# Two max-aggregating graph convolutions, then edge attention with a segmented softmax

A Trainium2 kernel in raw Bass, and a series of changes to it. Each change is traced through the code, then its result is given.

The kernel walks the edges and nodes in `G` groups, first through an edge network in chunks, then through two convolutions, then through an attention pass. Each engine runs its own software pipeline through `each`, which unrolls the first and last steps and puts the middle in a loop of two groups per trip. The pool engine gathers and scatters rows, the scalar engine copies indices and applies activations, the tensor engine transposes and multiplies into eight PSUM banks, and the vector engine does sums, scans and normalisation. Many buffers have two halves chosen by `parity`, and the steps of a group are counted on semaphores through `wait` and `wait_fill`.

## The inputs

The reference program's inputs, by name, type and shape:

~~~text
x: float32 [50000, 64]
src: int32 [25000]
dst: int32 [25000]
edge_attr_2: float32 [25000, 2]
edge_attr_3: float32 [25000, 3]
L0_gnn_W1: float32 [25, 64, 64]
L0_gnn_root1: float32 [64, 64]
L0_gnn_bias1: float32 [64]
L0_gnn_W2: float32 [25, 64, 64]
L0_gnn_root2: float32 [64, 64]
L0_gnn_bias2: float32 [64]
L1_gnn_Wd1: float32 [3, 64]
L1_gnn_bd1: float32 [64]
L1_gnn_g1: float32 [64]
L1_gnn_b1: float32 [64]
L1_gnn_Wd2: float32 [64, 64]
L1_gnn_bd2: float32 [64]
L1_gnn_g2: float32 [64]
L1_gnn_b2: float32 [64]
L1_gnn_W1: float32 [64, 64]
L1_gnn_W2: float32 [64, 64]
L1_gnn_W3: float32 [64, 64]
~~~

## The kernel

This version passes the check below. Parts that the changes do not touch are left out, as marked.

~~~python
from contextlib import ExitStack
import concourse.bass as bass
from concourse import mybir
F32 = mybir.dt.float32
BF16 = mybir.dt.bfloat16
I32 = mybir.dt.int32
ALU = mybir.AluOpType
ACT = mybir.ActivationFunctionType
AX = mybir.AxisListType.X
P = 128
C = 64
K = 5
TPG = 4
EG = TPG * P
NPP = 8
NG = P * NPP
KC = 3
KO = K * C
ARENA = 12800
RESTART = -(2.0 ** 127)
SKIP = 1000000.0
EPS = 1e-5
class Group:
    def __init__(self, h, off):
        self.h, self.off = h, off
    def __add__(self, d):
        return Group(self.h, self.off + d)
    def __sub__(self, d):
        return Group(self.h, self.off - d)
    @property
    def parity(self):
        return self.off % 2
    def times(self, per, plus=0):
        if self.h is None:
            return per * self.off + plus
        return self.h * (2 * per) + (per * self.off + plus)
# ... lines 37 to 40 left out
    def within(self, n):
        return self.h is not None or 0 <= self.off < n
class Steps:
    def __init__(self, sem, names):
        self.sem, self.names = sem, names.split()
# ... lines 46 to 50 left out
def wait(eng, steps, g, name=None):
    value = steps.at(g, name)
    if not isinstance(value, int) or value > 0:
        eng.wait_ge(steps.sem, value)
def wait_fill(eng, sems, g, per):
    value = g.uses(per)
    if not isinstance(value, int) or value > 0:
        eng.wait_ge(sems[g.parity], value)
def build(nc, a, out):
    E = a["src"].shape[0]
    N = a["x"].shape[0]
    EGROUPS = -(-E // EG)
    NGROUPS = -(-N // NG)
    assert EGROUPS == NGROUPS and EGROUPS % 2 == 1
    G = EGROUPS
    TILES = G * TPG
    MT = 2 * TPG
    MG = -(-TILES // MT)
    TAILP = (N - (NGROUPS - 1) * NG) // NPP
# ... lines 70 to 72 left out
    REST = E % P
    with ExitStack() as ctx:
        def sb(name, shape, dt=F32):
            return ctx.enter_context(nc.sbuf_tensor(name, shape, dt))
        def sem(name):
            return ctx.enter_context(nc.semaphore(name))
        def pair(name):
            return [sem(name + "_even"), sem(name + "_odd")]
        def steps(name, names):
            return Steps(sem(name), names)
        def signals(prefix, names):
            return {n: steps(f"{prefix}_{n}", n) for n in names.split()}
        T1 = nc.dram_tensor("T1", (2 * N, C), F32, kind="Internal").ap()
        T2 = nc.dram_tensor("T2", (2 * N, C), F32, kind="Internal").ap()
        restart_d = nc.dram_tensor("restart_d", (TILES * P,), BF16, kind="Internal").ap()
# ... lines 88 to 109 left out
        DT = sb("DT", [P, MG * MT // 2, P])
# ... lines 111 to 113 left out
            def __init__(self, start=0):
                self.at = start
# ... lines 116 to 166 left out
        V = conv_mem.take([P, TPG, K * C])
        ZT = [conv_mem.take([P, KC, P]) for _ in (0, 1)]
        Z = [conv_mem.take([P, TPG, KC * P]) for _ in (0, 1)]
# ... lines 170 to 177 left out
        XT = [att_mem.take([P, EG]) for _ in (0, 1)]
# ... lines 179 to 187 left out
        PREP = 7
        COLS = len(turns) + 2 * K * 4
        ROW_LOADS = 16 * 19
        WEIGHTS = 16 * (2 * (K + 3) + 2 * MT + 8 + 1 + 2 * len(mcol))
        bank = [ctx.enter_context(nc.psum_tensor(f"bank{i}", [P, 512], F32)) for i in range(8)]
# ... lines 193 to 206 left out
        def each(eng, step, before, after, n=G, ahead=2):
            first = 3
            pairs = (n - ahead - first) // 2
            for g in range(-before, first):
                step(Group(None, g))
            with eng.Fori(0, pairs) as h:
                step(Group(h, first))
                step(Group(h, first + 1))
            for g in range(first + 2 * pairs, n + after):
                step(Group(None, g))
        def tiles_of(t, g):
            return t[:, bass.ds(g.times(TPG), TPG)]
        def half_of(g):
            return slice(g.parity * TPG, g.parity * TPG + TPG)
# ... lines 221 to 224 left out
        def end_of(eng, steps_, n=G):
            eng.wait_ge(steps_.sem, n * len(steps_.names))
        NEWTON = "seed " + " ".join(f"n{i}{c}" for i in range(3) for c in "abc")
# ... lines 228 to 251 left out
        def scatter_done(eng, s):
            for par in (0, 1):
                eng.wait_ge(s["scattered"][par], 16 * TPG * ((G + 1 - par) // 2))
        def node_stores_done(eng, s, per):
            for par in (0, 1):
                eng.wait_ge(s["nstore"][par], per * ((G + 1 - par) // 2))
        @block.sync
        def _(sp):
# ... lines 260 to 294 left out
            ZP = 80
            for T in (T1, T2):
                sp.dma_start(T.rearrange("(p r two) c -> two p r c", p=ZP, two=2)[1],
                             zero[0:ZP, :].unsqueeze(1).broadcast_to([ZP, N // ZP, C])).then_inc(s_zero, 16)
            def node_rows(view, g):
                if g.h is None and g.off == NGROUPS - 1:
# ... lines 301 to 304 left out
            def step1(g):
                if (g + 2).within(G):
# ... lines 307 to 309 left out
                    rows, p = node_rows(a["x"], n)
                    sp.dma_start(nx[n.parity][0:p], rows).then_inc(s["nload"][n.parity], 16)
                if g.within(G):
                    wait(sp, s["out"], g, "out")
# ... lines 314 to 320 left out
            def step2(g):
                if (g + 1).within(G):
                    n = g + 1
                    wait(sp, t["xn"], n - 2)
                    sp.sem_inc(sp_gate, 1)
                    wait(sp, t["out"], n - 2, "acc")
                    sp.sem_inc(sp_gate, 1)
                    rows, p = node_rows(T1n, n)
                    sp.dma_start(nt[n.parity][0:p], rows).then_inc(t["nload"][n.parity], 16)
                    rows, p = node_rows(a["x"], n)
                    sp.dma_start(nx[n.parity][0:p], rows).then_inc(t["nload"][n.parity], 16)
                if (g - 1).within(G):
                    n = g - 1
# ... lines 334 to 341 left out
        def _(pool):
            pool.memset(ident[:, :], 0.0).then_inc(s_id, 1)
            pool.wait_ge(s_id, 1)
            pool.affine_select(out=ident[:, :], in_=ident[:, :], compare_op=ALU.not_equal, fill=1.0, base=0,
                               pattern=[[-1, P]], channel_multiplier=1).then_inc(s_id, 1)
            half_bound = pool.to_reg(2 * N - 1)
            out_bound = pool.to_reg(N - 1)
            def gather(g, s, table, width, sets):
                for k in range(sets):
                    for j in range(TPG):
                        pool.indirect_dma_start(
                            out=gath[g.parity][:, j, k, 0:width], out_offset=None, in_=table,
                            in_offset=bass.IndirectOffsetOnAxis(gidx[g.parity][:, k * TPG + j:k * TPG + j + 1], 0),
                        ).then_inc(s["gathered"][g.parity], 16)
            def scatter(g, s, table, bound):
                for j in range(TPG):
                    pool.indirect_dma_start(
                        out=table,
                        out_offset=bass.IndirectOffsetOnAxis(sidx[g.parity][:, j:j + 1], 0),
                        in_=srow[g.parity][:, j, :], in_offset=None, bounds_check=bound, oob_is_err=False,
                    ).then_inc(s["scattered"][g.parity], 16)
            def conv(s, table, width, target, read, ahead):
                def step(g):
                    if (g + ahead).within(G):
                        n = g + ahead
                        wait(pool, s["gidx"], n)
                        wait(pool, s[read], n - 2)
                        pool.sem_inc(pool_gate, 1)
                        gather(n, s, table, width, 1)
                    if (g - 1).within(G):
                        n = g - 1
                        if n.h is None and n.off == 0:
                            pool.wait_ge(s_zero, 32)
                        wait(pool, s["sidx"], n)
                        wait(pool, s["row"], n)
                        pool.sem_inc(pool_gate, 1)
                        scatter(n, s, target, half_bound)
                each(pool, step, ahead, 1, ahead=ahead)
            conv(cs[1], a["x"], C, T1, "ecen", 3)
            scatter_done(pool, cs[1])
            node_stores_done(pool, cs[1], 16)
            conv(cs[2], T1n, 2 * C, T2, "h", 2)
            scatter_done(pool, cs[2])
            node_stores_done(pool, cs[2], 32)
            def step(g):
                if (g + 2).within(G):
                    n = g + 2
                    wait(pool, at["gidx"], n, "dst")
                    wait(pool, at["x1"], n - 2, "src")
                    pool.sem_inc(pool_gate, 1)
                    gather(n, at, T2n, 2 * C, 2)
                if (g - 1).within(G):
                    n = g - 1
                    wait(pool, at["sidx"], n)
                    wait(pool, at["fin"], n, "out")
                    pool.sem_inc(pool_gate, 1)
                    scatter(n, at, out, out_bound)
            each(pool, step, 2, 1)
            scatter_done(pool, at)
        @block.scalar
        def _(act):
            act.wait_ge(s_mem, 7)
            for i in (0, 1):
                W = a[f"L0_gnn_W{i + 1}"]
                for k0 in range(K):
                    lo = C * (k0 % 2)
                    act.dma_start(Wk[i][lo:lo + C, k0 // 2],
                                  W.rearrange("(k1 k0) i o -> k0 i k1 o", k0=K)[k0]).then_inc(s_w, 16)
                for q in (0, 1):
                    act.dma_start(root[i][C * q:C * q + C, C * q:C * q + C], a[f"L0_gnn_root{i + 1}"])\
                        .then_inc(s_w, 16)
                act.dma_start(bias[i][:, :], a[f"L0_gnn_bias{i + 1}"].rearrange("(a c) -> a c", a=1)
                              .broadcast_to([P, C])).then_inc(s_w, 16)
            for j in range(MT):
                act.dma_start(Wd1[4 * j:4 * j + 3, j, :], a["L1_gnn_Wd1"]).then_inc(s_w, 16)
                act.dma_start(Wd1[4 * j + 3:4 * j + 4, j, :], a["L1_gnn_bd1"].rearrange("(a c) -> a c", a=1))\
                    .then_inc(s_w, 16)
            for q in (0, 1):
                act.dma_start(Wd2[C * q:C * q + C, q, :], a["L1_gnn_Wd2"]).then_inc(s_w, 16)
                act.dma_start(Wqk[0:C, q, :], a["L1_gnn_W1"]).then_inc(s_w, 16)
                act.dma_start(Wqk[C:P, q, :], a["L1_gnn_W2"]).then_inc(s_w, 16)
                act.dma_start(Wv[C:P, q, :], a["L1_gnn_W3"]).then_inc(s_w, 16)
                for n, t in mcol.items():
                    act.dma_start(t[C * q:C * q + C, :], a[f"L1_gnn_{n}"].rearrange("(c a) -> c a", a=1))\
# ... lines 426 to 428 left out
            act.wait_ge(s_w, WEIGHTS)
            nc.scalar.mul(Wqk[C:P, :, :], Wqk[C:P, :, :], -1.0).then_inc(s_neg, 1)
            act.wait_ge(s_col, COLS)
            def step(g):
                if (g + 2).within(MG):
                    e = g + 2
                    wait(act, m1["turn"], e - 2)
                    act.activation(e3s[e.parity][:, :].rearrange("p (t c) -> p t c", c=4),
                                   E3x[:, bass.ds(e.times(MT), MT), :], ACT.Copy).then_inc(m1["copy"].sem, 1)
                if (g + 1).within(MG):
                    e = g + 1
                    wait(act, m1["turn"], e)
                    wait(act, m1["product"], e - 2)
                    act.activation(e3T[e.parity], bank[e.parity][0:4 * MT, 0:P], ACT.Copy)\
                        .then_inc(m1["turned"].sem, 1)
                if g.within(MG):
                    wait(act, m1["keep"], g)
                    wait(act, m1["var"], g - 2)
                    act.activation(mq[g.parity][:, :, :], mc[:, bass.ds(g.times(MT), MT), :], ACT.Square)\
                        .then_inc(m1["square"].sem, 1)
# ... lines 449 to 451 left out
            def step(g):
                if (g + 1).within(MG):
                    e = g + 1
                    wait(act, m2["turn"], e)
                    wait(act, m2["product"], e - 2)
                    act.activation(mg[e.parity], bank[e.parity][:, :], ACT.Gelu, scale=mcol["g1"][:, :],
                                   bias=mcol["b1"][:, :]).then_inc(m2["gelu"].sem, 1)
                if g.within(MG):
                    wait(act, m2["keep"], g)
                    wait(act, m2["var"], g - 2)
                    act.activation(mq[g.parity][:, :, :], mc[:, bass.ds(g.times(MT), MT), :], ACT.Square)\
                        .then_inc(m2["square"].sem, 1)
# ... lines 464 to 466 left out
            def step(g):
                wait(act, m3["turn"], g)
                act.activation(DT[:, bass.ds(g.times(MT // 2), MT // 2), :],
                               bank[4 + g.parity][:, :].rearrange("p (t e) -> p t e", e=P), ACT.Gelu,
                               scale=mcol["g2"][:, :], bias=mcol["b2"][:, :]).then_inc(m3["gelu"].sem, 1)
            each(act, step, 0, 0, MG)
            def conv(n):
                s = cs[n]
                ahead = 3 if n == 1 else 2
                def step(g):
                    if (g + ahead).within(G):
                        e = g + ahead
                        wait_fill(act, s["gathered"], e - 2, 16 * TPG)
                        act.activation(gidx[e.parity][:, 0:TPG], tiles_of(srcI, e), ACT.Copy)\
                            .then_inc(s["gidx"].sem, 1)
                    if (g - 1).within(G):
                        e = g - 1
                        wait_fill(act, s["scattered"], e - 2, 16 * TPG)
                        act.activation(sidx[e.parity][:, :], tiles_of(halfI, e), ACT.Copy)\
                            .then_inc(s["sidx"].sem, 1)
                    for j in range(TPG):
                        if g.within(G):
                            if j == 3:
                                wait(act, s["npe"], g, "nt")
                                act.activation(nhT[:, :], bank[6][:, :], ACT.Relu).then_inc(s["nts"].sem, 1)
                            wait(act, s["pe"], g, f"t{j}")
                            act.activation(ZT[j % 2][:, :, :], bank[j % 2][:, 0:KC * P], ACT.Relu)\
                                .then_inc(s["zt"].sem, 1)
                    if n == 1 and (g + 2).within(G):
                        wait(act, s["ecen"], g + 2)
                        wait(act, s["evar"], g + 1)
                        act.activation(lnq[:, 0:TPG, :], lnc[:, half_of(g), :], ACT.Square)\
                            .then_inc(s["esq"].sem, 1)
                    if n == 1 and (g + 1).within(G):
                        wait(act, s["ncen"], g + 1)
                        wait(act, s["nvar"], g)
                        act.activation(nq[:, :, :], nln[:, :, :], ACT.Square).then_inc(s["nsq"].sem, 1)
                    if (g - 1).within(G):
                        e = g - 1
                        wait(act, s["at"], e)
                        act.activation(srow[e.parity][:, :, :], bank[5][:, 0:TPG * C], ACT.Copy)\
                            .then_inc(s["row"].sem, 1)
                each(act, step, ahead, 1, ahead=ahead)
            conv(1)
            conv(2)
            def step(g):
                if (g + 2).within(G):
                    e = g + 2
                    wait_fill(act, at["gathered"], e - 2, 32 * TPG)
                    for k, t in ((0, srcI), (1, dstI)):
                        act.activation(gidx[e.parity][:, k * TPG:(k + 1) * TPG], tiles_of(t, e), ACT.Copy)\
                            .then_inc(at["gidx"].sem, 1)
                if (g - 1).within(G):
                    e = g - 1
                    wait_fill(act, at["scattered"], e - 2, 16 * TPG)
                    act.activation(sidx[e.parity][:, :], tiles_of(outI, e), ACT.Copy).then_inc(at["sidx"].sem, 1)
                if (g + 1).within(G):
                    wait(act, at["cen"], g + 1)
                    wait(act, at["var"], g)
                    act.activation(lnq[:, :, :], lnc[:, :, :], ACT.Square).then_inc(at["sq"].sem, 1)
                if g.within(G):
                    wait(act, at["s1"], g, "lm")
                    wait(act, at["s2"], g - 1, "scan")
                    act.activation(pp[:, :], lm[:, :], ACT.Exp).then_inc(at["exp"].sem, 1)
                    wait(act, at["s1"], g, "cut")
                    act.activation(d0[:, :], dm[:, :], ACT.Exp).then_inc(at["exp"].sem, 1)
                if (g + 1).within(G):
                    e = g + 1
                    wait(act, at["xt"], e)
                    wait(act, at["q"], e - 2, "q2")
                    act.activation(XT[e.parity][:, :], bank[e.parity][:, :], ACT.Relu).then_inc(at["xts"].sem, 1)
            each(act, step, 2, 1)
        @block.tensor
        def _(pe):
            pe.wait_ge(s_id, 2)
            pe.wait_ge(s_prep, PREP)
            for n, (v, _) in enumerate(turns):
                if n >= 8:
                    pe.wait_ge(s_col, n - 7)
                pe.transpose(bank[n % 8][:, 0:P], v, ident[:, :]).then_inc(s_tr, 1)
            pe.wait_ge(s_w, WEIGHTS)
            pe.wait_ge(s_neg, 1)
            pe.wait_ge(s_col, COLS)
            pe.wait_ge(s_wc, 9)
            def step(g):
                if (g + 1).within(MG):
                    e = g + 1
                    wait(pe, m1["copy"], e)
                    wait(pe, m1["turned"], e - 2)
                    pe.sem_inc(pe_gate, 1)
                    pe.transpose(bank[e.parity][0:4 * MT, 0:P], e3s[e.parity][:, :], ident[:, :])\
                        .then_inc(m1["turn"].sem, 1)
                if g.within(MG):
                    wait(pe, m1["turned"], g)
                    wait(pe, m1["keep"], g - 2)
                    pe.sem_inc(pe_gate, 1)
                    pe.matmul(bank[2 + g.parity][:, :], e3T[g.parity], Wd1[:, :, :].rearrange("k t c -> k (t c)"),
                              start=True, stop=True).then_inc(m1["product"].sem, 1)
            each(pe, step, 1, 0, MG)
            def turn_chunk(g, s, b):
                wait(pe, s["norm"], g)
                wait(pe, s["gelu"], g - 2)
                for q in range(MT // 2):
                    tr = pe.transpose(bank[b + g.parity][:, q * P:q * P + P], mx[g.parity][:, q * P:q * P + P],
                                      ident[:, :])
                tr.then_inc(s["turn"].sem, 1)
            def step(g):
                if (g + 1).within(MG):
                    turn_chunk(g + 1, m2, 0)
                if g.within(MG):
                    wait(pe, m2["gelu"], g)
                    wait(pe, m2["keep"], g - 2)
                    for q in range(MT // 2):
                        mm = pe.matmul(bank[2 + g.parity][:, q * P:q * P + P], mg[g.parity][:, q * P:q * P + P],
                                       Wd2[:, :, :].rearrange("k t c -> k (t c)"), start=True, stop=True)
                    mm.then_inc(m2["product"].sem, 1)
            each(pe, step, 1, 0, MG)
            each(pe, lambda g: turn_chunk(g, m3, 4), 0, 0, MG)
            def conv(n):
                s = cs[n]
                def turn_z(g, j):
# ... lines 588 to 592 left out
                    for c in range(KC):
                        tr = pe.transpose(bank[j % 2][:, c * P:c * P + P], Z[g.parity][:, j, c * P:c * P + P],
                                          ident[:, :])
                    tr.then_inc(s["pe"].sem, 1)
                def product(g, j):
                    wait(pe, s["zt"], g, f"zt{j}")
# ... lines 599 to 602 left out
                    for c in range(KC):
                        mm = pe.matmul(bank[2 + j % 2][:, 0:KO], ZT[j % 2][:, c, :],
                                       Wk[n - 1][:, c].rearrange("p k o -> p (k o)"),
                                       start=(c == 0), stop=(c == KC - 1))
                    mm.then_inc(s["pe"].sem, 1)
                def step(g):
                    if g.within(G):
                        turn_z(g, 0)
                        turn_z(g, 1)
                        product(g, 0)
                    if (g - 1).within(G):
                        e = g - 1
                        wait(pe, s["comb"], e, "msg")
                        wait(pe, s["agg"], e - 1)
                        pe.sem_inc(pe_gate, 1)
                        for j in range(TPG):
                            tr = pe.transpose(bank[4][0:C, j * P:j * P + P], msg[:, j, :], ident[:, :])
                        tr.then_inc(s["mt"].sem, 1)
                    if g.within(G):
                        turn_z(g, 2)
                        product(g, 1)
                        wait(pe, s["xn"], g)
                        wait(pe, s["nts"], g - 1)
                        pe.sem_inc(pe_gate, 1)
                        for q in range(4):
                            tr = pe.transpose(bank[6][:, q * P:q * P + P],
                                              nh[:, 2 * q:2 * q + 2, :].rearrange("p t c -> p (t c)"), ident[:, :])
                        tr.then_inc(s["npe"].sem, 1)
                        turn_z(g, 3)
                        product(g, 2)
                        wait(pe, s["nts"], g)
                        wait(pe, s["out"], g - 1, "out" if n == 1 else "acc")
                        for q in range(4):
                            mm = pe.matmul(bank[7][:, q * P:q * P + P], nhT[:, q * P:q * P + P], root[n - 1][:, :],
                                           start=True, stop=True)
                        mm.then_inc(s["npe"].sem, 1)
                        product(g, 3)
                    if (g - 1).within(G):
                        e = g - 1
                        wait(pe, s["agg"], e)
                        wait(pe, s["row"], e - 1)
                        pe.sem_inc(pe_gate, 1)
                        for j in range(TPG):
                            tr = pe.transpose(bank[5][:, j * C:j * C + C], agg[e.parity][:, j * P:j * P + P],
                                              ident[0:C, 0:C])
                        tr.then_inc(s["at"].sem, 1)
                each(pe, step, 0, 1)
            conv(1)
            conv(2)
            def step(g):
                if (g - 1).within(G):
                    e = g - 1
                    wait(pe, at["s2"], e, "scan")
                    wait(pe, at["fin"], e - 2, "y")
                    for j in range(TPG):
                        tr = pe.transpose(bank[6 + e.parity][:, j * P:j * P + P], sums[e.parity][:, j * P:j * P + P],
                                          ident[:, :])
                    tr.then_inc(at["rt"].sem, 1)
                if (g + 1).within(G):
                    e = g + 1
                    wait(pe, at["xn"], e)
                    wait(pe, at["xts"], e - 2)
                    pe.sem_inc(pe_gate, 1)
                    for j in range(TPG):
                        tr = pe.transpose(bank[e.parity][:, j * P:j * P + P],
                                          xn[:, j], ident[:, :])
                    tr.then_inc(at["xt"].sem, 1)
                    wait(pe, at["xts"], e)
                    for b, W, reader, name in ((2, Wqk, "s1", "step"), (4, Wv, "s2", "pv")):
                        wait(pe, at[reader], e - 2, name)
                        pe.matmul(bank[b + e.parity][:, :], W[:, :, :].rearrange("p t c -> p (t c)"),
                                  XT[e.parity][:, :], start=True, stop=False, skip_group_check=True)
                        for j in (0, 1):
                            mm = pe.matmul(bank[b + e.parity].rearrange("p (t h e) -> p h t e", h=2, e=P)[:, j],
                                           spread[:, j, :], DT[:, bass.ds(e.times(TPG // 2), TPG // 2), :],
                                           start=False, stop=(j == 1), skip_group_check=True)
                        mm.then_inc(at["q"].sem, 1)
            each(pe, step, 1, 1)
        @block.vector
        def _(dve):
            V_ = nc.vector
            V_.memset(rows_i[:, 0], 0).then_inc(s_mem, 1)
            V_.memset(rows_i[:, 1], int(SKIP)).then_inc(s_mem, 1)
            V_.memset(rows_i[:, 2:4], -1).then_inc(s_mem, 1)
            V_.memset(ea2[:, :, :], 0.0).then_inc(s_mem, 1)
            V_.memset(ea3[:, :, :], 0.0).then_inc(s_mem, 1)
            for t in (Wk[0][C:P, KC - 1], Wk[1][C:P, KC - 1], root[0][:, :], root[1][:, :],
                      Wd1[:, :, :], Wd2[:, :, :], Wv[:, :, :], spread[:, :, :]):
                V_.memset(t, 0.0)
            V_.memset(E3x[:, :, :], 1.0).then_inc(s_mem, 1)
            V_.memset(zero[:, :], 0.0).then_inc(s_mem, 1)
            n = 0
            def prep(ins):
                nonlocal n
                ins.then_inc(s_prep, 1)
                n += 1
# ... lines 699 to 733 left out
            for w, p, b in ((Wd1, 4 * MT, MT), (Wd2, P, 2), (bd2, P, 1)):
                total, mean = wsum[0:p, 0, 0:b], wsum[0:p, 1, 0:b]
                V_.tensor_reduce(total, w[:, :, :], AX, ALU.add).then_inc(s_wc, 1)
                dve.wait_ge(s_wc, n + 1)
                V_.tensor_scalar(mean, total, -1.0 / C, None, ALU.mult).then_inc(s_wc, 1)
                dve.wait_ge(s_wc, n + 2)
                V_.tensor_tensor(w[:, :, :], w[:, :, :], mean.unsqueeze(2).broadcast_to([p, b, C]), ALU.add)\
# ... lines 741 to 748 left out
            def chunk_of(t, g):
                return t[:, bass.ds(g.times(MT), MT), :]
# ... lines 751 to 756 left out
            def roots(s, n):
                end_of(dve, s["var"], MG)
                V_.tensor_scalar(mst[:, 1, :], mst[:, 0, :], 1.0 / C, EPS, ALU.mult, ALU.add).then_inc(s_mvar, 1)
                dve.wait_ge(s_mroot, n)
                V_.reciprocal(mst[:, 1, :], mst[:, 2, :]).then_inc(s_mem, 1)
                dve.wait_ge(s_mem, 7 + n)
            def norm(g, s):
                wait(dve, s["turn"], g - 2)
                V_.tensor_tensor(as_chunk(mx[g.parity]), chunk_of(mc, g),
                                 mst[:, 1, bass.ds(g.times(MT), MT)].unsqueeze(2).broadcast_to([P, MT, C]),
                                 ALU.mult).then_inc(s["norm"].sem, 1)
            def step(g):
                if g.within(MG):
                    wait(dve, m1["product"], g)
                    V_.tensor_copy(chunk_of(mc, g), as_chunk(bank[2 + g.parity][:, :]))\
                        .then_inc(m1["keep"].sem, 1)
                if (g - 1).within(MG):
                    var(g - 1, m1)
# ... lines 775 to 777 left out
            def step(g):
                if (g + 1).within(MG):
                    norm(g + 1, m2)
                if g.within(MG):
                    wait(dve, m2["product"], g)
                    V_.tensor_tensor(chunk_of(mc, g), as_chunk(bank[2 + g.parity][:, :]),
                                     bd2[:, :, :].broadcast_to([P, MT, C]), ALU.add).then_inc(m2["keep"].sem, 1)
                if (g - 1).within(MG):
                    var(g - 1, m2)
# ... lines 787 to 808 left out
            def conv(n):
# ... lines 810 to 812 left out
                def scaled(g):
                    wait(dve, s["norm"], g, last_newton)
                    wait(dve, s["z"], g - 1, "z3")
                    V_.tensor_tensor(a0r[:, :, :], tiles_of(A0, g),
                                     jy[:, 0:TPG].unsqueeze(2).broadcast_to([P, TPG, K]), ALU.mult)\
                        .then_inc(s["a0r"].sem, 1)
                def sum_ends(g):
                    wait_fill(dve, s["gathered"], g, 16 * TPG)
                    wait(dve, s["z"], g - 2, "z3")
                    V_.tensor_tensor(lnc[:, half_of(g), :], gath[g.parity][:, :, 0, 0:C],
                                     gath[g.parity][:, :, 0, C:2 * C], ALU.add).then_inc(s["h"].sem, 1)
                def spread_z(g, j):
# ... lines 825 to 832 left out
                    V_.tensor_tensor(Z[g.parity][:, j, 0:KO].rearrange("p (k c) -> p k c", c=C),
                                     lnc[:, i:i + 1, :].broadcast_to([P, K, C]),
                                     w.unsqueeze(2).broadcast_to([P, K, C]), ALU.mult).then_inc(s["z"].sem, 1)
                def scan(g):
                    wait(dve, s["mt"], g)
                    wait(dve, s["at"], g - 2)
                    wait(dve, s["agg"], g - 1)
                    V_.tensor_tensor_scan(agg[g.parity][:, :], restart[0:C, bass.ds(g.times(EG), EG)],
                                          bank[4][0:C, :], agg[1 - g.parity][:, EG - 1:EG], ALU.add, ALU.max)\
                        .then_inc(s["agg"].sem, 1)
                def weigh(g, j):
                    wait(dve, s["pe"], g, f"m{j}")
                    wait(dve, s["comb"], g - 1, "msg")
                    V_.tensor_tensor(V[:, j].rearrange("p (k o) -> p k o", o=C),
                                     bank[2 + j % 2][:, 0:KO].rearrange("p (k o) -> p k o", o=C),
                                     A1[:, bass.ds(g.times(TPG, j), 1), :].rearrange("p t k -> p (t k)")
                                     .unsqueeze(2).broadcast_to([P, K, C]), ALU.mult).then_inc(s["comb"].sem, 1)
                def add_knots(g):
                    wait(dve, s["comb"], g, "v3")
                    wait(dve, s["mt"], g - 1)
                    V_.tensor_reduce(msg[:, :, :], V.rearrange("p j (k o) -> p j o k", o=C), AX, ALU.add)\
                        .then_inc(s["comb"].sem, 1)
                def node_in(g):
                    if n == 1:
                        wait(dve, s["norm"], g + 1, last_newton)
                        wait(dve, s["npe"], g - 1, "nt")
                        V_.tensor_tensor(nh[:, :, :], nln[:, :, :],
                                         jy[:, TPG:].unsqueeze(2).broadcast_to([P, NPP, C]), ALU.mult)\
                            .then_inc(s["xn"].sem, 1)
                    else:
                        wait_fill(dve, s["nload"], g, 32)
                        wait(dve, s["npe"], g - 1, "nt")
                        V_.tensor_tensor(nh[:, :, :], nt[g.parity][:, :, 0:C], nt[g.parity][:, :, C:2 * C], ALU.add)\
                            .then_inc(s["xn"].sem, 1)
                def node_out(g):
                    wait(dve, s["npe"], g, "nr")
                    wait_fill(dve, s["nstore"], g - 2, 16 if n == 1 else 32)
                    r = bank[7][:, :].rearrange("p (t c) -> p t c", c=C)
                    o = no[g.parity][:, :, :]
                    if n == 2:
                        V_.tensor_tensor(o, r, nx[g.parity][:, :, :], ALU.add).then_inc(s["out"].sem, 1)
                        wait(dve, s["out"], g, "acc")
                        r = o
                    V_.tensor_tensor(o, r, bias[n - 1][:, :].unsqueeze(1).broadcast_to([P, NPP, C]), ALU.add)\
                        .then_inc(s["out"].sem, 1)
                def sums(g):
                    wait(dve, s["norm"], g - 1, "eps")
                    if g.within(G):
                        wait_fill(dve, s["gathered"], g, 16 * TPG)
                        V_.tensor_reduce(jsum[:, 0:TPG], gath[g.parity][:, :, 0, 0:C], AX, ALU.add)\
                            .then_inc(s["esum"].sem, 1)
                    if (g - 1).within(G):
                        wait_fill(dve, s["nload"], g - 1, 16)
                        V_.tensor_reduce(jsum[:, TPG:], nx[1 - g.parity][:, :, :], AX, ALU.add)\
                            .then_inc(s["nsum"].sem, 1)
                def mean(g):
                    if g.within(G):
                        wait(dve, s["esum"], g)
                    if (g - 1).within(G):
                        wait(dve, s["nsum"], g - 1)
                    wait(dve, s["ecen"], g - 1)
                    wait(dve, s["ncen"], g - 2)
                    V_.tensor_scalar(jmean, jsum, -1.0 / C, None, ALU.mult).then_inc(s["norm"].sem, 1)
                def centre_rows(g):
                    wait(dve, s["norm"], g, "mean")
                    if g.within(G):
                        wait(dve, s["z"], g - 2, "z3")
# ... lines 900 to 902 left out
                    if (g - 1).within(G):
                        wait(dve, s["xn"], g - 2)
                        V_.tensor_tensor(nln[:, :, :], nx[1 - g.parity][:, :, :],
                                         jmean[:, TPG:].unsqueeze(2).broadcast_to([P, NPP, C]), ALU.add)\
# ... lines 907 to 914 left out
                def plus_eps(g):
                    if g.within(G):
                        wait(dve, s["evar"], g)
                    if (g - 1).within(G):
                        wait(dve, s["nvar"], g - 1)
                    V_.tensor_scalar(jv, jsum, 1.0 / C, EPS, ALU.mult, ALU.add).then_inc(s["norm"].sem, 1)
                def step(g):
                    now, ahead = g.within(G), (g + 1).within(G)
                    e = g + 2
                    stats = n == 1 and (e.within(G) or ahead)
                    def refine(*names):
                        if stats:
                            for k in names:
                                newton(s["norm"], e, k, jv, jy, jt)
                    if now:
                        node_in(g)
                    if ahead:
                        if n == 1:
                            scaled(g + 1)
                        else:
                            sum_ends(g + 1)
                    if now:
                        weigh(g, 0)
                    if stats:
                        sums(e)
                    if ahead:
                        spread_z(g + 1, 0)
                    if stats:
                        mean(e)
                    if (g - 1).within(G):
                        scan(g - 1)
                    if now:
                        weigh(g, 1)
                    if stats:
                        centre_rows(e)
                    if ahead:
                        spread_z(g + 1, 1)
                    if now:
                        weigh(g, 2)
                    if ahead:
                        spread_z(g + 1, 2)
                    if stats:
                        variances(e)
                    if ahead:
                        spread_z(g + 1, 3)
                    if stats:
                        plus_eps(e)
                    if now:
                        weigh(g, 3)
                    refine("seed", "n0a")
                    if now:
                        add_knots(g)
                    refine("n0b", "n0c")
                    if now:
                        node_out(g)
                    refine("n1a", "n1b", "n1c", "n2a", "n2b", "n2c")
# ... lines 971 to 973 left out
            V_.memset(mb[1][:, EG:EG + 1], 0.0).then_inc(s_mem, 1)
            V_.memset(sums[1][:, EG - 1:EG], 0.0).then_inc(s_mem, 1)
            dve.wait_ge(s_mem, 13)
            s1, s2, fin, nm = at["s1"], at["s2"], at["fin"], at["norm"]
            asum, amean, av, ay, a_t = (lns[:, k, :] for k in range(5))
            def x1_ends(g):
                wait_fill(dve, at["gathered"], g, 32 * TPG)
                X = x1[g.parity].rearrange("p (t e) c -> p t e c", e=2)
                wait(dve, fin, g - 2, "out")
                for slot, k in ((0, 1), (1, 0)):
                    V_.tensor_tensor(X[:, :, slot, :], gath[g.parity][:, :, k, 0:C], gath[g.parity][:, :, k, C:2 * C],
                                     ALU.add).then_inc(at["x1"].sem, 1)
            def centre_ends(g):
                wait(dve, at["x1"], g, "src")
                wait(dve, nm, g - 1, "eps")
                V_.tensor_reduce(asum, x1[g.parity], AX, ALU.add).then_inc(at["sum"].sem, 1)
                wait(dve, at["sum"], g)
                V_.tensor_scalar(amean, asum, -1.0 / C, None, ALU.mult).then_inc(nm.sem, 1)
                wait(dve, nm, g, "mean")
                wait(dve, at["xn"], g - 1)
                V_.tensor_tensor(lnc[:, :, :], x1[g.parity], amean.unsqueeze(2).broadcast_to([P, 2 * TPG, C]),
                                 ALU.add).then_inc(at["cen"].sem, 1)
# ... lines 996 to 998 left out
            def plus_eps(g):
                wait(dve, at["var"], g)
                V_.tensor_scalar(av, asum, 1.0 / C, EPS, ALU.mult, ALU.add).then_inc(nm.sem, 1)
            def normalise(g):
                wait(dve, nm, g, "n2c")
                wait(dve, at["xt"], g - 1)
                V_.tensor_tensor(xn.rearrange("p t (e c) -> p (t e) c", e=2), lnc[:, :, :],
                                 ay.unsqueeze(2).broadcast_to([P, 2 * TPG, C]), ALU.mult).then_inc(at["xn"].sem, 1)
            def cut_of(g):
                return restart[:, bass.ds(g.times(EG), EG)]
            def running_max(g):
                mx, before = mb[g.parity], mb[1 - g.parity]
                wait(dve, s1, g - 1, "step")
                V_.tensor_copy(mx[:, 0:1], before[:, EG:EG + 1]).then_inc(s1.sem, 1)
                wait(dve, s1, g, "carry")
# ... lines 1014 to 1050 left out
            def step(g):
                now, ahead = g.within(G), (g + 1).within(G)
                e = g + 1
                def refine(*names):
                    if ahead:
                        for k in names:
                            newton(nm, e, k, av, ay, a_t)
                if (g - 1).within(G):
                    finish(g - 1)
                if ahead:
                    x1_ends(e)
                    centre_ends(e)
                if now:
                    running_max(g)
                    below_max(g)
                if ahead:
                    variance(e)
                if now:
                    fall(g)
                if ahead:
                    plus_eps(e)
                if now:
                    cut_fall(g)
                refine("seed", "n0a")
                if now:
                    weigh_values(g)
                refine("n0b", "n0c", "n1a")
                if now:
                    running_sums(g)
                refine("n1b", "n1c", "n2a", "n2b", "n2c")
                if ahead:
                    normalise(e)
            each(dve, step, 1, 1)
_INS = ["x", "src", "dst", "edge_attr_2", "edge_attr_3", "L0_gnn_W1", "L0_gnn_root1", "L0_gnn_bias1", "L0_gnn_W2",
        "L0_gnn_root2", "L0_gnn_bias2", "L1_gnn_Wd1", "L1_gnn_bd1", "L1_gnn_g1", "L1_gnn_b1", "L1_gnn_Wd2",
        "L1_gnn_bd2", "L1_gnn_g2", "L1_gnn_b2", "L1_gnn_W1", "L1_gnn_W2", "L1_gnn_W3"]
def kernel(**inputs):
# ... lines 1088 to 1093 left out
    for name in _INS:
        v = _np.ascontiguousarray(inputs[name])
        arrays[f"in_{name}_dram"] = v
        args[name] = nc.dram_tensor(f"in_{name}_dram", v.shape, _mybir.dt.from_np(v.dtype), kind="ExternalInput").ap()
    shape = arrays["in_x_dram"].shape
    out = nc.dram_tensor("out_0_dram", shape, _mybir.dt.float32, kind="ExternalOutput").ap()
# ... lines 1100 to 1103 left out
~~~

## The check

Each version is built for the chip and then run in the instruction-level simulator with its race detector on. The run must end, and the outputs must be finite and agree with the reference within bounds. A version can fail by a data race (a PSUM bank conflict among them), a semaphore race, a deadlock, NaN or inf, wrong values, a read of memory that it has not written, or a refusal by the build. The simulator fills memory that was never written with NaN and refuses most reads of bytes that still belong to an earlier tile.

## Change 1, to the kernel above

~~~diff
--- before.py
+++ after.py
@@ -384,8 +384,8 @@
             scatter_done(pool, cs[2])
             node_stores_done(pool, cs[2], 32)
             def step(g):
-                if (g + 2).within(G):
-                    n = g + 2
+                if (g + 3).within(G):
+                    n = g + 3
                     wait(pool, at["gidx"], n, "dst")
                     wait(pool, at["x1"], n - 2, "src")
                     pool.sem_inc(pool_gate, 1)
@@ -396,7 +396,7 @@
                     wait(pool, at["fin"], n, "out")
                     pool.sem_inc(pool_gate, 1)
                     scatter(n, at, out, out_bound)
-            each(pool, step, 2, 1)
+            each(pool, step, 3, 1, ahead=3)
             scatter_done(pool, at)
         @block.scalar
         def _(act):
@@ -510,12 +510,6 @@
             conv(1)
             conv(2)
             def step(g):
-                if (g + 2).within(G):
-                    e = g + 2
-                    wait_fill(act, at["gathered"], e - 2, 32 * TPG)
-                    for k, t in ((0, srcI), (1, dstI)):
-                        act.activation(gidx[e.parity][:, k * TPG:(k + 1) * TPG], tiles_of(t, e), ACT.Copy)\
-                            .then_inc(at["gidx"].sem, 1)
                 if (g - 1).within(G):
                     e = g - 1
                     wait_fill(act, at["scattered"], e - 2, 16 * TPG)
@@ -524,6 +518,12 @@
                     wait(act, at["cen"], g + 1)
                     wait(act, at["var"], g)
                     act.activation(lnq[:, :, :], lnc[:, :, :], ACT.Square).then_inc(at["sq"].sem, 1)
+                if (g + 3).within(G):
+                    e = g + 3
+                    wait_fill(act, at["gathered"], e - 2, 32 * TPG)
+                    for k, t in ((0, srcI), (1, dstI)):
+                        act.activation(gidx[e.parity][:, k * TPG:(k + 1) * TPG], tiles_of(t, e), ACT.Copy)\
+                            .then_inc(at["gidx"].sem, 1)
                 if g.within(G):
                     wait(act, at["s1"], g, "lm")
                     wait(act, at["s2"], g - 1, "scan")
@@ -535,7 +535,7 @@
                     wait(act, at["xt"], e)
                     wait(act, at["q"], e - 2, "q2")
                     act.activation(XT[e.parity][:, :], bank[e.parity][:, :], ACT.Relu).then_inc(at["xts"].sem, 1)
-            each(act, step, 2, 1)
+            each(act, step, 3, 1, ahead=3)
         @block.tensor
         def _(pe):
             pe.wait_ge(s_id, 2)
@@ -650,34 +650,34 @@
             conv(1)
             conv(2)
             def step(g):
-                if (g - 1).within(G):
-                    e = g - 1
-                    wait(pe, at["s2"], e, "scan")
-                    wait(pe, at["fin"], e - 2, "y")
+                if g.within(G):
+                    wait(pe, at["s2"], g, "scan")
+                    wait(pe, at["fin"], g - 2, "y")
                     for j in range(TPG):
-                        tr = pe.transpose(bank[6 + e.parity][:, j * P:j * P + P], sums[e.parity][:, j * P:j * P + P],
+                        tr = pe.transpose(bank[6 + g.parity][:, j * P:j * P + P], sums[g.parity][:, j * P:j * P + P],
                                           ident[:, :])
                     tr.then_inc(at["rt"].sem, 1)
                 if (g + 1).within(G):
                     e = g + 1
+                    pairs = DT[:, bass.ds(e.times(TPG // 2), TPG // 2), :]
+                    products = ((2, Wqk, "s1", "step"), (4, Wv, "s2", "pv"))
+                    for b, _, reader, name in products:
+                        wait(pe, at[reader], e - 2, name)
+                        for j in (0, 1):
+                            pe.matmul(bank[b + e.parity].rearrange("p (t h e) -> p h t e", h=2, e=P)[:, j],
+                                      spread[:, j, :], pairs, start=(j == 0), stop=False, skip_group_check=True)
                     wait(pe, at["xn"], e)
                     wait(pe, at["xts"], e - 2)
                     pe.sem_inc(pe_gate, 1)
                     for j in range(TPG):
-                        tr = pe.transpose(bank[e.parity][:, j * P:j * P + P],
-                                          xn[:, j], ident[:, :])
+                        tr = pe.transpose(bank[e.parity][:, j * P:j * P + P], xn[:, j], ident[:, :])
                     tr.then_inc(at["xt"].sem, 1)
                     wait(pe, at["xts"], e)
-                    for b, W, reader, name in ((2, Wqk, "s1", "step"), (4, Wv, "s2", "pv")):
-                        wait(pe, at[reader], e - 2, name)
+                    for b, W, _, _ in products:
                         pe.matmul(bank[b + e.parity][:, :], W[:, :, :].rearrange("p t c -> p (t c)"),
-                                  XT[e.parity][:, :], start=True, stop=False, skip_group_check=True)
-                        for j in (0, 1):
-                            mm = pe.matmul(bank[b + e.parity].rearrange("p (t h e) -> p h t e", h=2, e=P)[:, j],
-                                           spread[:, j, :], DT[:, bass.ds(e.times(TPG // 2), TPG // 2), :],
-                                           start=False, stop=(j == 1), skip_group_check=True)
-                        mm.then_inc(at["q"].sem, 1)
-            each(pe, step, 1, 1)
+                                  XT[e.parity][:, :], start=False, stop=True, skip_group_check=True)\
+                            .then_inc(at["q"].sem, 1)
+            each(pe, step, 1, 0)
         @block.vector
         def _(dve):
             V_ = nc.vector
~~~

The change issues the attention gathers and index copies three groups ahead, transposes `sums` in its own group's step, and lets the `spread` products open each bank with `W` added afterwards. Two things are to be checked: whether the single `start` per bank leaves both strided halves and the `W` product summed, and whether the reordered waits on `gathered`, `cen`, `scan` and `xn` can all be met.

A bank holds 512 fp32 columns. The `j == 0` product writes columns 0–127 and 256–383 with `start=True`, `j == 1` writes 128–255 and 384–511 with `start=False`, and `W` writes all 512 with `start=False`. The Trainium skill (PSUM — Partial Sum Buffer) states that a starting matmul clears the written bits of its whole bank on the quadrants it writes, and that a later one overwrites where a bit is clear and adds where it is set. So `j == 1` overwrites, and `W` adds to both halves. The transposes in between go to banks 0 and 1.

Scalar step `g` waits on `cen` of `g + 1`, then on `gathered` of `g + 1`. That gather was issued in pool step `g - 2`, and `x1_ends` has already waited for it before `cen` is signalled. Vector step `g`, which gives `scan` of `g` and `xn` of `g + 1`, needs from the tensor engine `q` of `g`, `rt` of `g - 1` and, in `normalise(g + 1)`, `xt` of `g`, all issued in tensor step `g - 1`. `each(pe, step, 1, 0)` ends at `G - 1`, so all `G` groups are transposed and every wait is met.

Verdict: it passes the check.

Result: the version passed the check.

## Change 2, on top of change 1

~~~diff
--- before.py
+++ after.py
@@ -670,14 +670,20 @@
                     wait(pe, at["xts"], e - 2)
                     pe.sem_inc(pe_gate, 1)
                     for j in range(TPG):
-                        tr = pe.transpose(bank[e.parity][:, j * P:j * P + P], xn[:, j], ident[:, :])
+                        tr = pe.transpose(bank[e.parity][:, j * P:j * P + P],
+                                          xn[:, j], ident[:, :])
                     tr.then_inc(at["xt"].sem, 1)
                     wait(pe, at["xts"], e)
-                    for b, W, _, _ in products:
+                    for b, W, reader, name in ((2, Wqk, "s1", "step"), (4, Wv, "s2", "pv")):
+                        wait(pe, at[reader], e - 2, name)
                         pe.matmul(bank[b + e.parity][:, :], W[:, :, :].rearrange("p t c -> p (t c)"),
-                                  XT[e.parity][:, :], start=False, stop=True, skip_group_check=True)\
-                            .then_inc(at["q"].sem, 1)
-            each(pe, step, 1, 0)
+                                  XT[e.parity][:, :], start=True, stop=False, skip_group_check=True)
+                        for j in (0, 1):
+                            mm = pe.matmul(bank[b + e.parity].rearrange("p (t h e) -> p h t e", h=2, e=P)[:, j],
+                                           spread[:, j, :], DT[:, bass.ds(e.times(TPG // 2), TPG // 2), :],
+                                           start=False, stop=(j == 1), skip_group_check=True)
+                        mm.then_inc(at["q"].sem, 1)
+            each(pe, step, 1, 1)
         @block.vector
         def _(dve):
             V_ = nc.vector
~~~

The change restores the `W`-then-`spread` accumulation and a trailing step in the tensor engine's attention loop, keeping the earlier `spread` products in front. Two things are to be checked: whether the `start=True` matmul with `W` discards what the earlier products left in `bank[b + e.parity]`, and whether the added step past the last group issues no instruction and no wait that cannot be met.

The early products write all 512 columns of `bank[b + e.parity]` and increment nothing. The later matmul with `W` has `start=True` and the output `bank[b + e.parity][:, :]`, and `XT[e.parity]` has `EG` = 512 columns, so it covers every column on all 128 partitions. It clears the bits, overwrites the data and sets the bits. The two `spread` matmuls then carry `start=False` and add once to their own halves. The early sums are discarded and each product counts once. `q` rises on the last matmul of each bank, twice a group as before the edit, and the repeated waits on `s1` and `s2` ask for counts already reached.

`each(pe, step, 1, 1)` ends with `g = G`. There `g.within(G)` compares `0 <= self.off < n` and is false, and `(g + 1).within(G)` is false as well. Both branches of `step` are skipped, so that step issues no transpose, matmul, semaphore increment or wait. Groups 0 to `G - 1` have had their `sums` transposed by then.

Verdict: it passes the check.

Result: the version passed the check.

## Change 3, on top of change 2

~~~diff
--- before.py
+++ after.py
@@ -659,13 +659,6 @@
                     tr.then_inc(at["rt"].sem, 1)
                 if (g + 1).within(G):
                     e = g + 1
-                    pairs = DT[:, bass.ds(e.times(TPG // 2), TPG // 2), :]
-                    products = ((2, Wqk, "s1", "step"), (4, Wv, "s2", "pv"))
-                    for b, _, reader, name in products:
-                        wait(pe, at[reader], e - 2, name)
-                        for j in (0, 1):
-                            pe.matmul(bank[b + e.parity].rearrange("p (t h e) -> p h t e", h=2, e=P)[:, j],
-                                      spread[:, j, :], pairs, start=(j == 0), stop=False, skip_group_check=True)
                     wait(pe, at["xn"], e)
                     wait(pe, at["xts"], e - 2)
                     pe.sem_inc(pe_gate, 1)
~~~

The change removes the early `spread` products from the tensor engine's attention step, leaving the later `W` and `spread` accumulation. Two things are to be checked: whether the remaining three matmuls alone give the full sum in `bank[b + e.parity]`, and whether the remaining waits on `s1` `step` and `s2` `pv` still precede every write to a bank that the vector engine reads.

For each of banks `2 + e.parity` and `4 + e.parity` three matmuls remain. `W` with `start=True` writes all 512 columns from `XT[e.parity]`. Then `j = 0` adds to columns 0–127 and 256–383, and `j = 1` adds to 128–255 and 384–511, both with `start=False`. The bits of all 512 columns were set by `W`, and matmuls complete in program order, so every column ends as the `W` product plus one `spread` product. `mm.then_inc(at["q"].sem, 1)` sits on the last of the three, so `q` rises only behind the full sum.

In the loop `wait(pe, at[reader], e - 2, name)` stands directly before the `W` matmul of its bank: `s1` `step` for banks 2 and 3, `s2` `pv` for banks 4 and 5. Group `e - 2` is the last one that used that bank. The transposes into banks 6 and 7 follow the wait on `fin` `y` of `g - 2`, and those into banks 0 and 1 follow `xts` of `e - 2`. Each write is thus behind its bank's last reader, and no removed line defined a name still used.

Verdict: it passes the check.

Result: the version passed the check.

## Change 4, to the kernel above

~~~diff
--- before.py
+++ after.py
@@ -660,6 +660,13 @@
                     tr.then_inc(at["rt"].sem, 1)
                 if (g + 1).within(G):
                     e = g + 1
+                    pairs = DT[:, bass.ds(e.times(TPG // 2), TPG // 2), :]
+                    products = ((2, Wqk, "s1", "step"), (4, Wv, "s2", "pv"))
+                    for b, _, reader, name in products:
+                        wait(pe, at[reader], e - 2, name)
+                        for j in (0, 1):
+                            pe.matmul(bank[b + e.parity].rearrange("p (t h e) -> p h t e", h=2, e=P)[:, j],
+                                      spread[:, j, :], pairs, start=(j == 0), stop=False, skip_group_check=True)
                     wait(pe, at["xn"], e)
                     wait(pe, at["xts"], e - 2)
                     pe.sem_inc(pe_gate, 1)
~~~

The change adds `spread` products into the attention banks ahead of the `xn` transposes, and keeps the existing `W` and `spread` accumulation after them. Two things are to be checked: whether the later `start=True` matmul replaces the added partial sums so that `spread` counts once, and whether the earlier waits on `s1` `step` and `s2` `pv` for `e - 2` can be met at that point.

The added products fill both halves of `bank[b + e.parity]` and signal nothing. Behind them stands the unchanged `W` matmul with `start=True` on `bank[b + e.parity][:, :]`, which is all 512 columns and 128 partitions. It clears the written bits and overwrites, so the added partial sums vanish. The two `spread` matmuls after it carry `start=False` and add to set bits, once per column. `q` is incremented only on the last of these.

In tensor step `g` the added waits ask for `s1` `step` and `s2` `pv` of `e - 2`, which is `g - 1`. The vector engine works on that group in its step `g - 1`. From the tensor engine that step needs `rt` of `g - 2`, issued in tensor step `g - 1`, `q` of `g - 1`, issued in step `g - 2`, and, for `normalise(g)`, `xt` of `g - 1`, also from step `g - 2`. The transposes that give `rt` of `g - 1` come at the head of step `g`, in front of the added waits. Nothing that vector step `g - 1` needs is queued behind them, so they are met.

Verdict: it passes the check.

Result: the version passed the check.

## Change 5, on top of change 1

~~~diff
--- before.py
+++ after.py
@@ -665,7 +665,7 @@
                         wait(pe, at[reader], e - 2, name)
                         for j in (0, 1):
                             pe.matmul(bank[b + e.parity].rearrange("p (t h e) -> p h t e", h=2, e=P)[:, j],
-                                      spread[:, j, :], pairs, start=(j == 0), stop=False, skip_group_check=True)
+                                      spread[:, j, :], pairs, start=True, stop=False, skip_group_check=True)
                     wait(pe, at["xn"], e)
                     wait(pe, at["xts"], e - 2)
                     pe.sem_inc(pe_gate, 1)
~~~

The change sets `start=True` on both early `spread` matmuls of each bank instead of on the first alone. Two things are to be checked: whether the columns written for `j == 0` keep their written bits so that the later `W` matmul with `start=False` adds to them, and whether the `s1` `step` and `s2` `pv` waits cover the bank's earlier readers before these writes.

In each bank `j == 0` writes columns 0–127 and 256–383, and `j == 1` writes 128–255 and 384–511, on all 128 partitions. Both now carry `start=True`. By the Trainium skill (PSUM — Partial Sum Buffer), such a matmul clears the written bits of the entire 2 KiB bank on the quadrants it touches, whichever columns it writes, and leaves the data. The `j == 1` matmul therefore clears the bits of the 256 columns that `j == 0` had just set, then sets only its own 256.

The `W` matmul follows with `start=False` over all 512 columns. On the `j == 1` columns the bit is set and it adds. On the `j == 0` columns the bit is clear and it overwrites, so the first `spread` product is lost there. This happens in banks 2 to 5 alike, so both the scores from `Wqk` and the values from `Wv` lack that term in half their columns.

The waits are untouched: `s1` `step` and `s2` `pv` of `e - 2` still stand before the first write to each bank. The order is right and the numbers are not.

Verdict: it gives wrong values.

Result: the version gave wrong values.

~~~text
output 0 (50000, 64): relative error 2.507e-01 (under 2e-2 is asked for); farthest at (8007, 36): 1.3158767223358154 for 5.487330913543701
~~~
